# A change to a kernel

A Trainium2 kernel in raw Bass. Each change is traced through the code before it is run; then its result is given, and at the end why.

## The inputs

From the reference program:

~~~python
kernel_name = 'mk_seq_preln_d1_jaxref_r8_92be91'
_drawn_inputs = setup_inputs
def setup_inputs(seed: int=0):
    np.random.seed(seed)
    _w = jnp.asarray
    def _L0_attn_setup():
        import jax, jax.numpy as jnp
        import numpy as np
        B, L, D = (2, 256, 256)
        H, HK = (32, 8)
        HD = D // H
        W = 128
        key = jax.random.key(seed)
        ks = jax.random.split(key, 5)
        s = 1.0 / np.sqrt(D).astype(np.float32)
        return {'x': jax.random.normal(ks[0], (B, L, D), jnp.float32), 'wq': jax.random.normal(ks[1], (D, D), jnp.float32) * s, 'wk': jax.random.normal(ks[2], (D, HK * HD), jnp.float32) * s, 'wv': jax.random.normal(ks[3], (D, HK * HD), jnp.float32) * s, 'wo': jax.random.normal(ks[4], (D, D), jnp.float32) * s}
    _L0_attn_in = _L0_attn_setup()
    def _L0_ffn_setup():
        import jax, jax.numpy as jnp
        import numpy as np
        E, TOPK, H, I, NSH = (8, 2, 256, 640, 2)
        B, S = (2, 128)
        key = jax.random.key(seed)
        ks = jax.random.split(key, 8)
        sc = 0.02
        return {'x': jax.random.normal(ks[0], (B, S, H), dtype=jnp.float32), 'w_router': jax.random.normal(ks[1], (E, H), dtype=jnp.float32), 'wg': jax.random.normal(ks[2], (E, I, H), dtype=jnp.float32) * sc, 'wu': jax.random.normal(ks[3], (E, I, H), dtype=jnp.float32) * sc, 'wd': jax.random.normal(ks[4], (E, H, I), dtype=jnp.float32) * sc, 'sg': jax.random.normal(ks[5], (NSH, I, H), dtype=jnp.float32) * sc, 'su': jax.random.normal(ks[6], (NSH, I, H), dtype=jnp.float32) * sc, 'sd': jax.random.normal(ks[7], (NSH, H, I), dtype=jnp.float32) * sc}
    _L0_ffn_in = _L0_ffn_setup()
    _d = {'L0_attn_x': _L0_attn_in['x'], 'L0_attn_wq': _L0_attn_in['wq'], 'L0_attn_wk': _L0_attn_in['wk'], 'L0_attn_wv': _L0_attn_in['wv'], 'L0_attn_wo': _L0_attn_in['wo'], 'L0_ffn_w_router': _L0_ffn_in['w_router'], 'L0_ffn_wg': _L0_ffn_in['wg'], 'L0_ffn_wu': _L0_ffn_in['wu'], 'L0_ffn_wd': _L0_ffn_in['wd'], 'L0_ffn_sg': _L0_ffn_in['sg'], 'L0_ffn_su': _L0_ffn_in['su'], 'L0_ffn_sd': _L0_ffn_in['sd']}
    _x0 = _d['L0_attn_x']
    _d['L0_attn_x'] = jax.random.normal(jax.random.fold_in(jax.random.key(seed), 1), (2, 1024, 256), dtype=_x0.dtype)
    del _x0
    return _d
def setup_inputs(seed=0):
    import zlib
    import numpy as np
    out = dict(_drawn_inputs(seed))
    spreads = {}
    factors = {'L0_ffn_w_router': 3.41, 'L0_ffn_wg': 2.991, 'L0_ffn_wu': 2.963, 'L0_ffn_wd': 2.961}
    for name, (base, spread) in spreads.items():
        noise = np.random.default_rng([zlib.crc32(name.encode()), seed]).standard_normal(out[name].shape)
        drawn = base * np.exp(spread * noise) if base else spread * noise
        out[name] = jnp.asarray(drawn.astype(out[name].dtype))
    for name, factor in factors.items():
        out[name] = (out[name] * factor).astype(out[name].dtype)
    return out
~~~

## The kernel

This version passes the check below. Parts that the changes do not touch are left out, as marked.

~~~python
from contextlib import ExitStack
import numpy as np
import concourse.bass as bass
from concourse import mybir
P = 128
B, L, D = 2, 1024, 256
T = B * L
NT = T // P
H, KV, HD = 32, 8, 8
REP = H // KV
BAND = 128
E, TOPK, I, NSH = 8, 2, 640, 2
KD = D // P
KI = I // P
NC = 4
CT = T // NC
# ... lines 17 to 22 left out
BOUNDED = 40.0
ROUNDING = 1.02
TWO_ONES = 1.0 + 0x3F80 / 2.0 ** 23
PARTS = 3
# ... lines 27 to 31 left out
HALF = P // 2
assert PAIR_ROWS + FIRST_PART <= HALF
# ... lines 34 to 36 left out
assert KI * D == BW
# ... lines 38 to 50 left out
FIRST = 1
# ... lines 52 to 73 left out
def exponentials():
    plain = iter([(PLAIN, a, kt) for a in range(QP) for kt in plain_of(a)])
    special = {j: (kind, a, None) for kind, where in ((MIXED, MIXED_AT), (MERGED, MERGED_AT)) for a, j in enumerate(where)}
    return [special[j] if j in special else next(plain) for j in range(len(special) + sum(len(plain_of(a)) for a in range(QP)))]
EXPS = exponentials()
# ... lines 79 to 94 left out
def issue_order():
    order = [e for products, _ in TURNS for e in products if isinstance(e, int)]
# ... lines 97 to 99 left out
ISSUE = issue_order()
ISSUE_NO = {e: i for i, e in enumerate(ISSUE)}
def buffers():
    buf = {}
    for i, e in enumerate(ISSUE):
# ... lines 105 to 133 left out
def value_order():
    order = [v for back in range(2) for _, values in TURNS for v in values if len(v) == 2 + back]
    order = [unit(*v[0:2]) for v in order]
    assert sorted(order) == list(range(UNITS))
    return {k: i for i, k in enumerate(order)}
# ... lines 139 to 142 left out
NMERGE = 2 * QP
def masks_before(k):
    a, kt = UNIT[k]
    m = 3 + 4 * (a - 1)
    if kt in plain_of(a):
        return None
    if a == 0:
        return {source_of(0): 2, own_of(0): 3}[k]
    return {below_of(a): m + 2, source_of(a): m + 3, own_of(a): m + 4}[k]
STEPS = NSH * KI
XT_BANK = (4, 6, 6, 6)
FIRST_O = (6, 2 * BUF[NEXP - 3])
TURN = {1: -1, 2: 6, 3: 13}
def turned(step, after):
# ... lines 157 to 162 stand in the diff
    k_scr = nc.dram_tensor("k_scr", [PARTS, NG * HD, L], BF16).ap()
    shift_scr = nc.dram_tensor("shift_scr", [NG, SHIFT_ROWS, REP * KT, P], BF16).ap()
    w_scr = nc.dram_tensor("w_scr", [E * BLOCKS, P, 2, BW], F32).ap()
    o_scr = nc.dram_tensor("o_scr", [QC, NG, REP, 2 * HD, CT], F32).ap()
    xn_scr = nc.dram_tensor("xn_scr", [T + P, D], F32).ap()
    ctx = ExitStack()
    with ctx:
        def sb(name, shape, dt=F32):
            return ctx.enter_context(nc.sbuf_tensor(name, shape, dt))[tuple(slice(None) for _ in shape)]
        def sem(name):
            return ctx.enter_context(nc.semaphore(name))
        xres = sb("xres", [P, NT, D])
        ident = sb("ident", [P, P])
        stats = sb("stats", [P, TPC, 6])
# ... lines 177 to 191 left out
        column = sb("column", [P, P])
# ... lines 193 to 206 left out
        before = sb("before", [P, P], BF16)
# ... lines 208 to 215 left out
        def at(name, shape, dt, word):
            return nc.alloc_sbuf_tensor_at(name, shape, dt, offset=start + 4 * word)[tuple(slice(None) for _ in shape)]
# ... lines 218 to 224 left out
        parts = at("parts", [P, 2, 3, PARTS, CT], BF16, 0)
# ... lines 226 to 278 left out
        kst = carve(2 * L // 2).bitcast(BF16).rearrange("p (s k) -> p s k", s=2)
# ... lines 280 to 284 left out
        norm_row = carve(6)
# ... lines 286 to 295 left out
        hidT = x2_words[:, 4 * D:4 * D + 2 * 2 * I].rearrange("p (s w k t) -> p s w k t", s=2, w=2, k=KI)
# ... lines 297 to 300 left out
        ps = ctx.enter_context(nc.psum_tensor("ps", [P, 8, 512], F32))[:, :, :]
# ... lines 302 to 321 left out
        c_xlo, s_hi, s_split, e_xlo, e_hThi, r_pos, r_pos_hot, r_place = (sem(n) for n in (
            "c_xlo", "s_hi", "s_split", "e_xlo", "e_hThi", "r_pos", "r_pos_hot", "r_place"))
        s_gu, s_act, s_hid, s_down, s_out = (sem(n) for n in ("s_gu", "s_act", "s_hid", "s_down", "s_out"))
        e_in = [sem("e_in0"), sem("e_in1")]
        e_tx, e_xT, e_gu, e_act, e_hid, e_th, e_hT, e_mm, e_y = (sem(n) for n in (
            "e_tx", "e_xT", "e_gu", "e_act", "e_hid", "e_th", "e_hT", "e_mm", "e_y"))
# ... lines 328 to 331 left out
        shift_low, shift_high = sem("shift_low"), sem("shift_high")
# ... lines 333 to 337 left out
        a_sq, a_norm, u_norm, u_top, u_root, u_row, u_flag = (sem(n) for n in (
            "a_sq", "a_norm", "u_norm", "u_top", "u_root", "u_row", "u_flag"))
        u_shift, u_step, a_normax = sem("u_shift"), sem("u_step"), sem("a_normax")
# ... lines 341 to 353 left out
        def layernorm(eng, src, dst, base, n0, xn_done, round_, sums=True):
# ... lines 355 to 369 left out
            for t in range(TPC):
                last = nc.vector.tensor_scalar(dst(t), src(t), meanvar[:, t, 0:1], rstd[:, t:t + 1],
                                               ALU.subtract, ALU.mult)
# ... lines 373 to 391 left out
        def store_parts(eng, c):
            b, qc = divmod(c, QC)
            for m in range(3):
# ... lines 395 to 397 left out
                eng.dma_start(rows.rearrange("a r t -> r a t"), parts[0:r, qc, m, :, :]).then_inc(qk_stored[qc], 16)
        @block.sync
        def _(sp):
# ... lines 401 to 404 left out
            for one in (*qk_stored, m_scores, shift_stored, *o_stored, c_proj, c_kept, m_shift, s_hid, s_out, e_xT,
                        e_hid, e_hT, e_y, e_xlo, e_mm, *w_stored, a_vsb, a_normax, c_lsb):
# ... lines 407 to 424 left out
            def load_stack(n, s):
                for half in range(2):
                    x0, r0 = half * (REP // 2 * L), half * HALF + FIRST_PART
                    for r, m in enumerate(PARTNERS):
# ... lines 429 to 431 left out
                        sp.dma_start(kst[r0:r0 + m * HD, s, :],
# ... lines 433 to 446 left out
            def load_shift(n, s, landed):
                for half in range(2):
                    r0, n0 = half * HALF + 1, half * (REP // 2 * KT)
# ... lines 450 to 567 left out
        def _(pool):
# ... lines 569 to 578 left out
            for p, rows in enumerate((xn_scr, out)):
                pool.dma_start(rows[T:T + P, :], zero).then_inc(e_added[p], 16)
            step(nc.gpsimd.memset(headsum[:, :, :], 1.0))
            for w, rows in enumerate((REP * HD, HD)):
# ... lines 583 to 599 left out
            nc.gpsimd.iota(column[:, :], [[1, P]], base=0, channel_multiplier=0,
# ... lines 601 to 607 left out
            nc.gpsimd.iota(prio[:, :, :], [[0, NT], [-1, E]], base=E, channel_multiplier=0,
                           allow_small_or_imprecise_dtypes=True).then_inc(const, 1)
            pool.wait_ge(a_xn, 2)
            step(nc.gpsimd.memset(vaug[:, :, :, :], 0.0))
            nc.gpsimd.memset(vaug[:, :, :, HD:2 * HD], 1.0).then_inc(vaug_ready, 1)
            pool.wait_ge(vaug_ready, 1)
            nc.gpsimd.memset(kst[:, :, :].bitcast(F32), TWO_ONES).then_inc(const, 1)
            pool.wait_ge(qst_zero, 1)
            pool.wait_ge(const, N_CONST)
            for half in range(2):
                pool.dma_start(qst[half * HALF:half * HALF + 1, :, :, :], kst[8 + 2 * half:10 + 2 * half, :, :]) \
                    .then_inc(qst_ones, 16)
            pool.wait_ge(a_xn, NC)
            for side, own in enumerate((True, False)):
                step(nc.gpsimd.memset(keep[:, side, :], 1.0))
# ... lines 623 to 629 stand in the diff
                                         base=(KT - 1) * P, pattern=[[-1, wide]], channel_multiplier=1))
            nc.gpsimd.affine_select(out=bandmask[:, :], in_=bandmask[:, :], compare_op=ALU.is_ge, fill=0.0,
                                    base=BAND - (KT - 1) * P, pattern=[[1, wide]], channel_multiplier=-1) \
                .then_inc(band_ready, 1)
            def keep_part(dst, src, own):
                nc.gpsimd.affine_select(
                    out=dst, in_=src, compare_op=ALU.is_ge if own else ALU.is_gt, fill=0.0, base=0,
                    pattern=[[0, REP], [-1 if own else 1, P]], channel_multiplier=1 if own else -1).then_inc(masked, 1)
            def exp_done(n, e):
                wait_apart(pool, s_free, n * NEXP + (BUFS + e + 1))
            def mask_pair(n, a):
                left, right = slice(0, P), slice(P, QW)
                both, own = prob[:, SLOT[source_of(a)]], prob[:, SLOT[own_of(a)]]
                exp_done(n, MERGED_AT[a])
# ... lines 644 to 700 left out
        def _(act):
# ... lines 702 to 705 left out
            def xT1_out(c):
                act.wait_ge(a_tp, c + 1)
                for k in range(KD if c else 1):
                    nc.scalar.copy(x1T[:, c % 2, k, :], ps[:, k, :]).then_inc(a_xT, 1)
            def first_parts(c, between):
# ... lines 711 to 713 left out
                def first(m):
                    act.wait_ge(a_proj, c * 3 + m + 1)
                    nc.scalar.copy(parts[0:rows(m), qc, m, 0, :], ps[0:rows(m), 2 + m, :]).then_inc(a_p0, 1)
                    if m == 2:
                        between()
                    act.wait_ge(a_p0, c * 3 + m + 1)
                    nc.scalar.activation(squares[0:rows(m), qc, m, :], parts[0:rows(m), qc, m, 0, :], ACT.Square) \
                        .then_inc(a_sq, 1)
                def second(m):
                    act.wait_ge(a_rem, c * 3 + m + 1)
                    nc.scalar.copy(parts[0:rows(m), qc, m, 1, :], rem[0:rows(m), qc, m, :]).then_inc(a_p1, 1)
# ... lines 725 to 733 left out
            def values_out(c):
# ... lines 735 to 737 left out
                nc.scalar.copy(vaug[:, b * KV:(b + 1) * KV, qc * TPC:(qc + 1) * TPC, 0:HD],
                               ps[:, 5, 0:TPC * KV * HD].rearrange("p (t g d) -> p g t d", t=TPC, g=KV)).then_inc(a_vsb, 1)
            act.dma_start(xres[:, TPC // 2:TPC, :], x[TPC // 2 * P:TPC * P, :].rearrange("(t p) d -> p t d", p=P)) \
                .then_inc(x_in[0], 16)
            for dst, w in ((wq_sb, wq), (wk_sb, wk), (wv_sb, wv), (wo_sb, wo), (wr_sb, wr)):
                act.dma_start(dst, w.rearrange("(k p) n -> p k n", p=P)).then_inc(wq_in if w is wq else w_in, 16)
            root(1)
            xT1_out(0)
            root(2)
            for c in range(NC):
                first_parts(c, (lambda: xT1_out(c + 1)) if c + 1 < NC else (lambda: None))
                if c + 2 < NC:
                    root(c + 3)
                values_out(c)
            act.wait_ge(u_top, 1)
            nc.scalar.activation(norm_row[0:1, 3:4], norm_row[0:1, 2:3], ACT.Sqrt).then_inc(u_root, 1)
            act.wait_ge(const, N_CONST)
# ... lines 755 to 761 stand in the diff
                first = (SLOT[k0] * REP * 2 + side0) * P
                apart_by = (SLOT[k1] * REP * 2 + side1) * P - first
                flat = prob.rearrange("p c h q -> p (c h q)")[:, first:first + 2 * apart_by]
                return flat.rearrange("p (s x) -> p s x", s=2)[:, :, 0:REP * QW] \
                    .rearrange("p s (h y) -> p h s y", y=QW)[:, :, :, 0:P]
            act.sem_inc(p_free, UNITS)
            for n in range(NG):
                for e, (kind, a, kt) in enumerate(EXPS):
                    for k in slots_written(e):
                        back, v = tenant_before(k)
                        act.wait_ge(p_free, n * UNITS + (UNITS * (1 - back) + VALUE_NO[v] + 1))
                    if kind == MERGED:
                        act.wait_ge(merged, n * NMERGE + (2 * a + 2))
                    else:
# ... lines 776 to 791 left out
            def x2_out(c):
                act.wait_ge(c_tp, c + 1)
                for k in range(KD):
                    nc.scalar.copy(x2T[:, 0, k, ds(c * CT, CT)], ps[:, XT_BANK[c] + k, :]).then_inc(c_xT, 1)
                act.dma_start(xn_scr[ds(c * CT, CT), :].rearrange("(t p) d -> p t d", p=P), xnc if c else xnc_first) \
                    .then_inc(c_kept, 16)
            def shared(c):
                for q in range(STEPS):
# ... lines 800 to 804 left out
                    nc.scalar.copy(hsh[:, q % HR, 0, :], hsf[:, q % 2, :]).then_inc(s_hi, 1)
# ... lines 806 to 816 left out
            def xT_out(j, p):
                act.wait_ge(e_tx, j + 1)
                nc.scalar.copy(xsT[:, p, 0], ps[:, 7, 0:D].rearrange("p (k t) -> p k t", k=KD)).then_inc(e_xT, 1)
            def hT_out(j, p):
                act.wait_ge(e_th, j + 1)
                nc.scalar.copy(hidT[:, p, 0].rearrange("p k t -> p (k t)"),
                               ps[:, 4:6, :].rearrange("p b n -> p (b n)")[:, 0:I]).then_inc(e_hThi, 1)
            def gate(j, p):
                act.wait_ge(e_gu, j + 1)
                nc.scalar.activation(gact[:, p, :], ps[:, 0:3, :].rearrange("p b n -> p (b n)")[:, 0:I], ACT.Silu) \
                    .then_inc(e_act, 1)
            xT_out(0, 0)
            xT_out(1, 1)
            gate(0, 0)
            def pair(i):
                for p in range(2):
                    j = i * 2 + p
                    hT_out(j, p)
                    gate(j + 1, 1 - p)
                    xT_out(j + 2, p)
            act.wait_ge(r_tiles, 5)
# ... lines 838 to 844 stand in the diff
            dve.sem_inc(a_p1, 3)
            dve.sem_inc(acc_free, 2)
            dve.sem_inc(y_free, 1)
            nc.vector.memset(squares[KV * HD:P, :, 2, :], 0.0).then_inc(first_const, 1)
            nc.vector.memset(qst[:, :, :, :].bitcast(F32), 0.0).then_inc(qst_zero, 1)
            def rows_of(c, t):
                return xres[:, c * TPC + t, :]
            def row_stats(c, tiles):
                if 0 in tiles:
                    dve.wait_ge(x_in[c], 16 if c else 32)
                for t in tiles:
                    nc.vector.bn_stats(stats[:, t, :], rows_of(c, t)).then_inc(dve_step, 1)
            def row_variances(c):
                for t in range(TPC):
                    wait_apart(dve, dve_step, c * A_LN + t + 1)
# ... lines 860 to 862 left out
            def rows_out(c):
# ... lines 864 to 866 left out
                for t in range(TPC):
                    nc.vector.tensor_scalar(xn1[:, c % 2, t, :], rows_of(c, t), meanvar[:, t, 0:1], rstd[:, t:t + 1],
                                            ALU.subtract, ALU.mult).then_inc(a_xn if t == TPC - 1 else dve_step, 1)
            def last_parts(c, ahead):
                qc = c % QC
                rows = lambda m: P if m < 2 else KV * HD
                def left_over(m):
                    r = rows(m)
                    dve.wait_ge(a_p0, c * 3 + m + 1)
                    nc.vector.tensor_tensor(rem[0:r, qc, m, :], ps[0:r, 2 + m, :], parts[0:r, qc, m, 0, :],
                                            ALU.subtract).then_inc(a_rem, 1)
# ... lines 878 to 881 left out
                def third(m):
                    r = rows(m)
                    dve.wait_ge(a_p1, c * 3 + (m + 1 + 3))
                    nc.vector.tensor_tensor(parts[0:r, qc, m, 2, :], rem[0:r, qc, m, :], parts[0:r, qc, m, 1, :],
                                            ALU.subtract).then_inc(a_p2, 1)
# ... lines 887 to 909 left out
            dve.wait_ge(a_tp, 1)
            nc.vector.tensor_copy(x1T[:, 0, 1, :], ps[:, 1, :]).then_inc(a_xT, 1)
            row_stats(1, range(TPC))
            row_variances(1)
            rows_out(1)
            for c in range(NC):
                last_parts(c, c + 2 < NC)
            dve.wait_ge(a_p2, NC * 3)
            dve.wait_ge(const, N_CONST)
            dve.wait_ge(u_row, 1)
            nc.vector.reduce_max(norm_row[0:1, 0:1], ps[0:1, 7, 0:64], AX)
            nc.vector.reduce_max(norm_row[0:1, 1:2], ps[0:1, 7, 64:96], AX).then_inc(u_step, 1)
            dve.wait_ge(u_step, 1)
            nc.vector.tensor_tensor(norm_row[0:1, 2:3], norm_row[0:1, 0:1], norm_row[0:1, 1:2], ALU.mult) \
                .then_inc(u_step, 1)
# ... lines 925 to 940 stand in the diff
                dve.wait_ge(band_ready, 1)
                with dve.Fori(0, NG) as g:
                    for q in range(REP * KT):
                        wait_apart(dve, m_scores, g * (REP * KT) + (q + 1) + FIRST)
                        w0 = (KT - 1 - q % KT) * P
                        nc.vector.tensor_tensor_reduce(
                            out=maxjunk[:, q % 2, :], in0=ps[:, 2 * (q % 2):2 * (q % 2) + 2, :].rearrange("p b n -> p (b n)"),
                            in1=bandmask[:, w0:w0 + L], scale=1.0, scalar=-3.0e38, op0=ALU.add, op1=ALU.max,
                            accum_out=rowmax[:, q:q + 1]).then_inc(m_free, 1)
                    dve.wait_ge(m_t, g + 1)
                    dve.wait_ge(shift_stored, g * 16 + (32 + FIRST))
                    nc.vector.tensor_scalar(shift[0:REP * KT, 0, :], ps[0:REP * KT, 7, 0:P], -1.0, None, ALU.mult) \
                        .then_inc(m_step, 1)
                    dve.wait_ge(m_step, g + 1)
                    nc.vector.scalar_tensor_tensor(out=shift[0:REP * KT, 1, :], in0=ps[0:REP * KT, 7, 0:P], scalar=-1.0,
                                                   in1=shift[0:REP * KT, 0, :], op0=ALU.mult, op1=ALU.subtract) \
# ... lines 957 to 964 left out
            def merge_pair(g, a):
                sides = slice(0 if a else 1, 2)
                for bank in range(2):
                    if bank == 0:
                        wait_apart(dve, s_ready, g * NEXP + (ISSUE_NO[MERGED_AT[a]] + 1))
                    wait_apart(dve, x_ready, g * NMERGE + (2 * a + bank + 1))
                    into = ps[:, 2 * BUF[MERGED_AT[a]] + bank, :].rearrange("p (h s q) -> p h s q", h=2, s=2)[:, :, sides, :]
# ... lines 972 to 974 left out
            def split(n, p, into, stored):
# ... lines 976 to 980 left out
                nc.vector.tensor_tensor(lo, raw[:, p, :], hi.bitcast(F32), ALU.subtract).then_inc(w_split, 1)
# ... lines 982 to 1050 left out
            def xT_copy(c):
# ... lines 1052 to 1054 left out
                nc.vector.tensor_tensor(x2T[:, 1, :, ds(c * CT, CT)], turned_rows,
                                        x2T[:, 0, :, ds(c * CT, CT)].bitcast(F32), ALU.subtract).then_inc(c_xlo, 1)
# ... lines 1057 to 1064 left out
                    for c in turned(step, i):
                        invert(c, i)
                for c in turned(step, 3):
                    normalize(c)
                for c in turned(step, 5):
                    new_rows(c)
                for c in turned(step, 7):
                    xT_copy(c)
                if step == 0:
                    logits_out(0)
                for c in turned(step, 9):
                    logits_out(c)
            def shared(c, between):
                for q in range(STEPS):
                    step = c * STEPS + q
# ... lines 1080 to 1096 stand in the diff
            merge_pair(NG - 1, 2)
            acc_out(NG - 1, 0)
            merge_pair(NG - 1, 3)
            add_first(0)
            add_first(1)
            first_rows()
            acc_out(NG - 1, 1)
            xT_copy(0)
            ahead_of(-1)
            base += NC * C_DVE - TPC
            count = [base]
            def link(ins):
                count[0] += 1
                ins.then_inc(dve_step, 1)
                dve.wait_ge(dve_step, count[0])
# ... lines 1112 to 1132 left out
            def weigh():
# ... lines 1134 to 1137 left out
                for k, w in enumerate((w1, w2)):
                    link(nc.vector.tensor_copy(w_parts[:, k, 0, :], w))
                    link(nc.vector.tensor_tensor(w_parts[:, k, 1, :], w, w_parts[:, k, 0, :].bitcast(F32), ALU.subtract))
# ... lines 1141 to 1153 left out
            def count_rows_last():
                scan_rows(0, (4, 8))
                link(nc.vector.tensor_tensor(pre, scan[0], total, ALU.subtract))
# ... lines 1157 to 1163 left out
            def count_tiles_last():
# ... lines 1165 to 1171 left out
                link(nc.vector.tensor_tensor(first_slot, ends, ntile, ALU.subtract))
                link(nc.vector.tensor_scalar(first_slot, first_slot, float(P), None, ALU.mult))
            def place():
                rank = ps[:, 6, 0:NT * E].rearrange("p (t e) -> p t e", t=NT)
                link(nc.vector.tensor_tensor(pre, pre, first_slot.unsqueeze(1).to_broadcast([P, NT, E]), ALU.add))
                nc.vector.tensor_tensor(pre, pre, rank, ALU.add).then_inc(r_place, 1)
                dve.wait_ge(r_place, 1)
                for slot, one in ((slot0, first), (slot1, second)):
                    link(nc.vector.tensor_tensor(eq, pre, one, ALU.mult))
                    link(nc.vector.reduce_sum(slot, eq, AX))
            def tiles_first():
                link(nc.vector.tensor_tensor(cmp, ends.unsqueeze(1).to_broadcast([P, NTILE, E]),
                                             steps[:, :].unsqueeze(2).to_broadcast([P, NTILE, E]), ALU.is_le))
                link(nc.vector.reduce_sum(tile_ef[:, :], cmp, AX))
                link(nc.vector.tensor_tensor(tile_first[:, 1:], tile_ef[:, 1:], tile_ef[:, 0:NTILE - 1], ALU.not_equal))
                nc.vector.scalar_tensor_tensor(out=tile_after[:, :], in0=tile_first[:, :], scalar=16.0, in1=adds_before[:, :],
                                               op0=ALU.mult, op1=ALU.add).then_inc(r_tiles, 1)
                link(nc.vector.tensor_scalar(tile_ef[:, :], tile_ef[:, :], float(E - 1), None, ALU.min))
                nc.vector.tensor_scalar(tile_need[:, :], tile_ef[:, :], 1.0, None, ALU.add).then_inc(r_tiles, 1)
                nc.vector.tensor_copy(tile_end[:, :], ends).then_inc(r_tiles, 1)
                link(nc.vector.tensor_scalar(slot_f[:, :], steps[:, :], 2.0, ends[:, E - 1:E], ALU.mult, ALU.is_lt))
                link(nc.vector.reduce_sum(pair_f, slot_f[:, :], AX))
                nc.vector.tensor_scalar(last_pairs[:, :], pair_f, -2.0, None, ALU.add).then_inc(r_tiles, 1)
# ... lines 1195 to 1202 left out
            def slot_rows(k):
                slot, tile_no, hot = (slot0, slot1)[k], wsum, tile_hot[k]
                over_tiles = lambda v, n: v.unsqueeze(2).to_broadcast([P, NT, n])
                link(nc.vector.tensor_copy(slot_no[:, :], slot))
                link(nc.vector.tensor_scalar(slot_no[:, :], slot_no[:, :], P.bit_length() - 1, None, ALU.arith_shift_right))
                link(nc.vector.tensor_copy(tile_no, slot_no[:, :]))
                nc.vector.scalar_tensor_tensor(out=slot, in0=tile_no, scalar=-float(P), in1=slot, op0=ALU.mult, op1=ALU.add) \
# ... lines 1210 to 1220 left out
            def place_rows(k):
                dve.wait_ge(r_pos, k + 1)
                nc.vector.tensor_tensor(pos_hot[k], column[:, :].unsqueeze(1).unsqueeze(1).to_broadcast([P, NT // TPC, TPC, P]),
# ... lines 1224 to 1226 left out
            def slot_table():
                dve.wait_ge(r_table, TOPK)
                link(nc.vector.tensor_copy(slot_w[:, :], ps[:, 6, NTILE:2 * NTILE]))
                link(nc.vector.tensor_tensor(slot_w[:, :], slot_w[:, :], ps[:, 6, 2 * NTILE:3 * NTILE], ALU.add))
                link(nc.vector.tensor_scalar(slot_f[:, :], ps[:, 6, 0:NTILE], 0.0, None, ALU.is_equal))
                link(nc.vector.tensor_tensor(slot_f[:, :], slot_f[:, :], row_no[:, :], ALU.mult))
                link(nc.vector.tensor_tensor(slot_f[:, :], slot_f[:, :], ps[:, 6, 0:NTILE], ALU.add))
                nc.vector.tensor_scalar(slot_to[:, :], slot_f[:, :], float(T), None, ALU.add).then_inc(r_index, 1)
                nc.vector.tensor_scalar(slot_from[:, :], ps[:, 6, 0:NTILE], float(T), None, ALU.add).then_inc(r_index, 1)
            def routing(step):
                if step == 24:
                    score_all()
                    select_first()
                if step == 25:
                    select_second()
                if step == 26:
                    weigh()
                if step == 27:
                    count_rows_first()
                    count_rows_last()
# ... lines 1247 to 1254 stand in the diff
                    slot_rows(0)
                    tiles_last()
                if step == 32:
                    slot_values(0)
                if step == 33:
                    place_rows(0)
                if step == 34:
                    slot_rows(1)
                if step == 35:
# ... lines 1264 to 1271 stand in the diff
                                        ps[:, 0:3, :].rearrange("p b n -> p (b n)")[:, I:2 * I], ALU.mult) \
                    .then_inc(e_hid, 1)
            def xT_low(j, p):
                dve.wait_ge(e_xT, j + 1 + FIRST)
                nc.vector.tensor_tensor(xsT[:, p, 1], ps[:, 7, 0:D].rearrange("p (k t) -> p k t", k=KD),
                                        xsT[:, p, 0].bitcast(F32), ALU.subtract).then_inc(e_xlo, 1)
            def hT_low(j, p):
                dve.wait_ge(e_hThi, j + 1)
                nc.vector.tensor_tensor(hidT[:, p, 1].rearrange("p k t -> p (k t)"),
                                        ps[:, 4:6, :].rearrange("p b n -> p (b n)")[:, 0:I],
                                        hidT[:, p, 0].rearrange("p k t -> p (k t)").bitcast(F32), ALU.subtract) \
                    .then_inc(e_hT, 1)
            def y_out(j, p):
                dve.wait_ge(e_mm, j + 1 + FIRST)
                wait_apart(dve, y_free, j + 1)
                nc.vector.tensor_scalar(ysb[:, p, :], ps[:, 6, 0:D], slot_w[:, ds(j, 1)], None, ALU.mult).then_inc(e_y, 1)
            for c in range(NC):
                shared(c, routing)
            xT_low(1, 1)
            up(0, 0)
            def routed_pair(i):
                for p in range(2):
                    j = i * 2 + p
                    hT_low(j, p)
                    xT_low(j + 2, p)
                    up(j + 1, 1 - p)
                    y_out(j, p)
            j = for_pairs(dve, 1, routed_pair) * 2 + 2
# ... lines 1300 to 1306 stand in the diff
            def transpose_x(c):
                pe.wait_ge(a_xn, c + 1)
                for k in range(KD):
                    for t in range(TPC):
                        last = nc.tensor.transpose(ps[:, k, t * P:(t + 1) * P], xn1[:, c % 2, t, k * P:(k + 1) * P],
                                                   ident[:, :])
                last.then_inc(a_tp, 1)
            def idle_turns(bank, n):
                for _ in range(n):
                    nc.tensor.transpose(ps[:, bank, 0:P], ident[:, :], ident[:, :])
            pe.wait_ge(ident_ready, 1)
            idle_turns(7, 30)
            transpose_x(0)
            idle_turns(7, 4)
            pe.wait_ge(first_const, N_FIRST)
# ... lines 1322 to 1347 left out
                        last = nc.tensor.matmul(ps[32 * m:32 * m + 32, 6, :], headsum[:, m // 2, :],
                                                squares[:, c % QC, m, :], start=True, stop=True)
                    last.then_inc(a_norm, 1)
                if c < NC - 1:
                    value_rows(range(TPC)).then_inc(a_v, 1)
                    squared_norms()
                else:
                    value_rows(range(TPC // 2))
                    squared_norms()
                    value_rows(range(TPC // 2, TPC)).then_inc(a_v, 1)
            pe.wait_ge(u_norm, 1)
            nc.tensor.transpose(ps[0:1, 7, 0:96], norm[0:96, :], ident[0:96, 0:96]).then_inc(u_row, 1)
            pe.wait_ge(u_flag, 2)
            pe.wait_ge(ones_ready, 1)
            nc.tensor.matmul(ps[:, 7, 128:129], ones_row[0:1, :], norm_row[0:1, 5:6], start=True, stop=True) \
# ... lines 1363 to 1370 stand in the diff
                        for qt in range(KT):
                            q = h * KT + qt
                            pe.wait_ge(m_free, n * (REP * KT) + (q + 1))
                            for half in range(2):
                                last = nc.tensor.matmul(ps[:, 2 * (q % 2) + half, :], gqst[0:ROWS, h, qt * P:(qt + 1) * P],
                                                        gkst[0:ROWS, half * 512:(half + 1) * 512], start=True, stop=True)
                            last.then_inc(m_scores, 1)
                    pe.wait_ge(m_free, n * (REP * KT) + (REP * KT + 2))
                    pe.wait_ge(m_shift, n + FIRST)
                    nc.tensor.transpose(ps[0:REP * KT, 7, 0:P], rowmax[:, :], ident[:, :]).then_inc(m_t, 1)
                pe.wait_ge(m_shift, NG + FIRST)
                pe.wait_ge(shift_in, 64)
            def score(s, bank, half, place, qt, tiles, kt):
                r0 = half * HALF
                return nc.tensor.matmul(
                    ps[:, bank, :].rearrange("p (h q) -> p h q", h=2)[:, :, place * P:(place + tiles) * P],
                    kst[r0:r0 + HALF, s, kt * P:(kt + 1) * P], qst[r0:r0 + HALF, s, :, qt * P:(qt + tiles) * P],
# ... lines 1388 to 1444 left out
            def turn_of(n, s, turn, t, before, after):
                products_of(n, s, turn, t, after)
                values_of(n, s, turn, t, before)
            def group(n, s, turn):
                for t in range(1, len(TURNS)):
                    turn_of(n, s, turn, t, True, True)
                turn_of(n + 1, 1 - s, turn + s, 0, True, True)
            pe.wait_ge(qst_ones, 32)
            for i in range(AHEAD):
                kind, _, kt = EXPS[ISSUE[i]]
                assert kind == PLAIN
                pe.wait_ge(shift_low, 1 if kt < KT // 2 else 2)
                pe.wait_ge(shift_high, 1 if kt < KT // 2 else 2)
                scores(0, 0, 0, i)
# ... lines 1459 to 1466 stand in the diff
            group(NG - 2, 0, NG // 2 - 1)
            def project(c, tiles):
                for t in tiles:
                    bank = 6 + t // 2 if c else FIRST_O[t // 2]
                    for k in range(KD):
                        last = nc.tensor.matmul(ps[:, bank, t % 2 * D:(t % 2 + 1) * D],
                                                numer[:, k, t * P:(t + 1) * P], wo_sb[:, k, :],
                                                start=(k == 0), stop=(k == KD - 1))
                    if t % 2:
                        last.then_inc(c_proj, 1)
            LAST_MERGE = max(t for t, (products, _) in enumerate(TURNS) if (QP - 1, 1) in products)
            last = (NG - 1, 1, NG // 2 - 1)
            for t in range(1, LAST_MERGE + 2):
                turn_of(*last, t, True, False)
# ... lines 1481 to 1524 left out
            def shared_up(c, q):
                pe.wait_ge(s_hid, c * STEPS + max(q - 1, 0) + FIRST)
                for half in range(2):
                    o = half * I + (q % KI) * P
                    for w, v in UP_PRODUCTS:
                        if q == 0 and half == 0 and v:
                            pe.wait_ge(c_xlo, c + 1)
                        for k in range(KD):
                            last = nc.tensor.matmul(ps[:, 2 * (q % 2) + half, :], wr_all[:, q // KI, k, w, o:o + P],
# ... lines 1534 to 1536 left out
            def shared_down(c, q):
# ... lines 1538 to 1540 left out
                o = (q % KI) * D
                for t in range(TPC):
                    for w, v in PRODUCTS:
                        last = nc.tensor.matmul(ps[:, 4 + t // 2, t % 2 * D:(t % 2 + 1) * D],
                                                hsh[:, q % HR, v, t * P:(t + 1) * P], wr_all[:, q // KI, 2, w, o:o + D],
# ... lines 1546 to 1557 left out
                last.then_inc(e_tx, 1)
            PIECES = [(n0, min(512, 2 * I - n0)) for n0 in range(0, 2 * I, 512)]
            def slot_tile(j):
                return pe.value_load(tile_slot[0:1, ds(j, 1)], min_val=0, max_val=WSLOTS - 1)
            def routed_up_first(j, p, slot, later=True):
                pe.wait_ge(e_xlo, j + 1 + FIRST)
                if later:
                    pe.wait_ge(e_act, j)
                routed_up(p, slot, PIECES[0:1])
            def routed_up(p, slot, pieces):
                for n0, n in pieces:
                    for k in range(KD):
                        for w, v in PRODUCTS:
                            last = nc.tensor.matmul(ps[:, n0 // 512, 0:n], xsT[:, p, v, k, :],
                                                    wr_all[:, ds(slot, 1), k, w, n0:n0 + n].rearrange("p o n -> p (o n)"),
                                                    start=(k == 0 and w + v == 0),
                                                    stop=(k == KD - 1 and (w, v) == PRODUCTS[-1]))
                return last
            def routed_hT(j, p):
                pe.wait_ge(e_hid, j + 1 + FIRST)
                pe.wait_ge(e_hT, j + FIRST)
                for k in range(KI):
# ... lines 1580 to 1589 stand in the diff
                                                start=(k == 0 and w + v == 0),
                                                stop=(k == KI - 1 and (w, v) == PRODUCTS[-1]))
                last.then_inc(e_mm, 1)
            def routed_rest(j, p, slot_next, half_next, between=lambda: None):
                routed_hT(j, p)
                slot_next = slot_next()
                routed_up(1 - p, slot_next, PIECES[1:2])
                loaded = between()
                routed_up(1 - p, slot_next, PIECES[2:]).then_inc(e_gu, 1)
                if half_next is not None:
                    routed_xT(j + 2, p, half_next)
                return slot_next, loaded
            def shared(c):
                pe.wait_ge(c_xT, (c + 1) * KD)
                for q in range(STEPS):
# ... lines 1605 to 1615 left out
                    if step in TABLE_STEPS:
                        slot_products(TABLE_STEPS.index(step))
# ... lines 1618 to 1631 left out
                shared(c)
            slot = slot_tile(0)
            routed_up_first(0, 0, slot, later=False)
            routed_up(0, slot, PIECES[1:]).then_inc(e_gu, 1)
            routed_up_first(1, 1, slot_tile(1))
            def pair_of_tiles(i):
                j = i * 2
                slot_1, (slot_0, slot_2) = routed_rest(j, 0, lambda: slot_tile(j + 1), i + 1,
                                                       lambda: (slot_tile(j), slot_tile(j + 2)))
                routed_down(j, 0, slot_0)
                routed_up_first(j + 2, 0, slot_2)
                _, slot_3 = routed_rest(j + 1, 1, lambda: slot_2, i + 1, lambda: slot_tile(j + 3))
                routed_down(j + 1, 1, slot_1)
                routed_up_first(j + 3, 1, slot_3)
            pe.wait_ge(s_out, NC * TPC + FIRST)
            j = for_pairs(pe, 1, pair_of_tiles, True) * 2 + 2
# ... lines 1648 to 1654 stand in the diff
    from concourse.bass_utils import run_bass_kernel_spmd
    def expert_layout(gate, up, down):
        n = gate.shape[0]
        g = gate.transpose(0, 2, 1).reshape(n, KD, P, 1, I)
        u = up.transpose(0, 2, 1).reshape(n, KD, P, 1, I)
        gu = np.concatenate([g, u], axis=3).reshape(n, KD, P, BW)
        d = down.transpose(0, 2, 1).reshape(n, KI, P, D).transpose(0, 2, 1, 3).reshape(n, 1, P, BW)
        return np.concatenate([gu, d], axis=1).reshape(n * BLOCKS, P, BW)
    a = {k[3:]: np.asarray(v) for k, v in inputs.items()}
    arrays = {
        "x": a["attn_x"].reshape(T, D),
        "wq": a["attn_wq"].reshape(D, KV, REP, HD).transpose(0, 1, 3, 2).reshape(D, D),
         "wk": a["attn_wk"], "wv": a["attn_wv"], "wo": a["attn_wo"],
        "w_router": a["ffn_w_router"].T,
# ... lines 1669 to 1678 left out
~~~

## The check

Each version is built for the chip and then run in the instruction-level simulator with its race detector on. The run must end, and the outputs must be finite and agree with the reference within bounds. A version can fail by a data race, a semaphore race, a deadlock, NaN or inf, wrong values, a read of memory that it has not written, or a refusal by the build. The simulator fills memory that was never written with NaN and refuses most reads of bytes that still belong to an earlier tile.

## Change 1, to the kernel above

~~~diff
--- before.py
+++ after.py
@@ -157,6 +157,7 @@
     return [c for c, x in TURN.items() if step == x + after]
 EXP_STEP, RANK_STEP, TABLE_STEPS = 23, 27, (36, 37)
 HOT = 3
+LAST_PARTS = ((0, 2), (2, KI))
 CONST_ROW = ((0, 0, L // 2), (0, L // 2, L), (1, 0, L))
 def build(nc, x, wq, wk, wv, wo, wr, wexp, wsh, out):
     q_scr = nc.dram_tensor("q_scr", [PARTS, NG, HD, REP * L], BF16).ap()
@@ -623,7 +624,7 @@
                 nc.gpsimd.affine_select(out=keep[:, side, :], in_=keep[:, side, :], compare_op=ALU.is_ge if own else ALU.is_gt, fill=0.0,
                                         base=0, pattern=[[-1 if own else 1, P]], channel_multiplier=1 if own else -1) \
                     .then_inc(keep_ready, 1)
-            pool.wait_ge(shift_low, 3)
+            pool.wait_ge(shift_low, 4)
             wide = (2 * KT - 1) * P
             step(nc.gpsimd.memset(bandmask[:, :], MASKED))
             step(nc.gpsimd.affine_select(out=bandmask[:, :], in_=bandmask[:, :], compare_op=ALU.is_gt, fill=0.0,
@@ -755,7 +756,7 @@
             act.wait_ge(ones_ready, 1)
             nc.scalar.activation(exp_of_one[0:1, :], ones_row[0:1, 0:1], ACT.Exp)
             act.wait_ge(u_shift, 1)
-            for s, k0, k1 in CONST_ROW:
+            for s, k0, k1 in CONST_ROW[0:2]:
                 nc.scalar.copy(kst[HALF:HALF + 1, s, k0:k1], ps[HALF:HALF + 1, 7, 128:129].to_broadcast([1, k1 - k0])) \
                     .then_inc(shift_high, 1)
             def probs_of(k0, side0, k1, side1):
@@ -838,7 +839,10 @@
             j = for_pairs(act, 1, pair) * 2 + 2
             hT_out(j, 0)
             gate(j + 1, 1)
-            hT_out(j + 1, 1)
+            act.wait_ge(e_th, j + 2)
+            for k0, k1 in LAST_PARTS:
+                nc.scalar.copy(hidT[:, 1, 0, k0:k1].rearrange("p k t -> p (k t)"),
+                               ps[:, 4:6, :].rearrange("p b n -> p (b n)")[:, k0 * P:k1 * P]).then_inc(e_hThi, 1)
         @block.vector
         def _(dve):
             dve.sem_inc(m_free, 2)
@@ -925,16 +929,19 @@
             dve.wait_ge(u_step, 2)
             nc.vector.tensor_scalar(norm_row[0:1, 2:3], norm_row[0:1, 2:3], SCALE * SCALE * ROUNDING, 1e30,
                                     ALU.mult, ALU.min).then_inc(u_top, 1)
-            dve.wait_ge(u_root, 1)
-            nc.vector.tensor_scalar(norm_row[0:1, 4:5], norm_row[0:1, 3:4], BOUNDED, None, ALU.is_le).then_inc(u_step, 1)
+            dve.wait_ge(u_top, 1)
+            nc.vector.tensor_scalar(norm_row[0:1, 4:5], norm_row[0:1, 2:3], BOUNDED * BOUNDED, None, ALU.is_le).then_inc(u_step, 1)
             dve.wait_ge(u_step, 3)
             nc.vector.tensor_scalar(flag[0:1, :], norm_row[0:1, 4:5], -1.0, 1.0, ALU.mult, ALU.add).then_inc(u_flag, 1)
+            dve.wait_ge(u_root, 1)
             nc.vector.scalar_tensor_tensor(out=norm_row[0:1, 5:6], in0=norm_row[0:1, 3:4], scalar=-1.0 / SCALE,
                                            in1=norm_row[0:1, 4:5], op0=ALU.mult, op1=ALU.mult).then_inc(u_flag, 1)
             dve.wait_ge(u_shift, 1)
             for s, k0, k1 in CONST_ROW:
                 nc.vector.tensor_copy(kst[0:1, s, k0:k1], ps[0:1, 7, 128:129].to_broadcast([1, k1 - k0])) \
                     .then_inc(shift_low, 1)
+            dve.wait_ge(shift_high, 2)
+            nc.vector.tensor_copy(kst[HALF:HALF + 1, 1, :], kst[HALF:HALF + 1, 0, :]).then_inc(shift_low, 1)
             base = NC * A_DVE
             dve.wait_ge(u_flag, 2)
             with dve.If(dve.value_load(flag[0:1, 0:1], min_val=0, max_val=1) > 0):
@@ -1080,17 +1087,21 @@
                     dve.wait_ge(s_act, step + 1)
                     nc.vector.tensor_tensor(hsf[:, q % 2, :], gsh[:, q % 2, :], ps[:, 2 * (q % 2) + 1, :], ALU.mult) \
                         .then_inc(s_hid, 1)
+                    between(step)
                     dve.wait_ge(s_hi, step + 1)
                     nc.vector.tensor_tensor(hsh[:, q % HR, 1, :], hsf[:, q % 2, :], hsh[:, q % HR, 0, :].bitcast(F32),
                                             ALU.subtract).then_inc(s_split, 1)
                     ahead_of(step)
-                    between(step)
+                    if step == TABLE_STEPS[-1]:
+                        slot_table()
                 if c == NC - 1:
                     xT_low(0, 0)
                 dve.wait_ge(s_down, c + 1)
                 for t in range(TPC):
                     nc.vector.tensor_tensor(x_rows(c, t), x_rows(c, t), ps[:, 4 + t // 2, t % 2 * D:(t % 2 + 1) * D],
                                             ALU.add).then_inc(s_out, 1)
+                if c == NC - 2:
+                    tiles_first()
             merge_pair(NG - 1, 1)
             invert(0, INVERT - 1)
             normalize(0)
@@ -1247,8 +1258,6 @@
                 if step == 28:
                     count_tiles_first()
                     count_tiles_last()
-                if step == 29:
-                    tiles_first()
                 if step == 30:
                     place()
                 if step == 31:
@@ -1264,8 +1273,6 @@
                     slot_values(1)
                 if step == 36:
                     place_rows(1)
-                if step == 37:
-                    slot_table()
             def up(j, p):
                 dve.wait_ge(e_act, j + 1)
                 nc.vector.tensor_tensor(hid[:, p, :], gact[:, p, :],
@@ -1300,7 +1307,12 @@
             hT_low(j, 0)
             up(j + 1, 1)
             y_out(j, 0)
-            hT_low(j + 1, 1)
+            for i, (k0, k1) in enumerate(LAST_PARTS):
+                dve.wait_ge(e_hThi, j + 2 + i)
+                nc.vector.tensor_tensor(hidT[:, 1, 1, k0:k1].rearrange("p k t -> p (k t)"),
+                                        ps[:, 4:6, :].rearrange("p b n -> p (b n)")[:, k0 * P:k1 * P],
+                                        hidT[:, 1, 0, k0:k1].rearrange("p k t -> p (k t)").bitcast(F32), ALU.subtract) \
+                    .then_inc(e_hT, 1)
             y_out(j + 1, 1)
         @block.tensor
         def _(pe):
@@ -1363,8 +1375,8 @@
                 .then_inc(u_shift, 1)
             pe.wait_ge(a_p2, NC * 3)
             with pe.If(pe.value_load(flag[0:1, 0:1], min_val=0, max_val=1) > 0):
-                pe.wait_ge(shift_low, 3)
-                pe.wait_ge(shift_high, 3)
+                pe.wait_ge(shift_low, 4)
+                pe.wait_ge(shift_high, 2)
                 with pe.Fori(0, NG) as n:
                     pe.wait_ge(m_in, n * STACK_IN + STACK_IN)
                     for h in range(REP):
@@ -1459,8 +1471,7 @@
             pe.wait_ge(shift_low, 2)
             pe.wait_ge(shift_high, 2)
             turn_of(0, 0, 0, 0, False, True)
-            pe.wait_ge(shift_low, 3)
-            pe.wait_ge(shift_high, 3)
+            pe.wait_ge(shift_low, 4)
             with pe.Fori(0, NG // 2 - 1) as it:
                 group(it * 2, 0, it)
                 group(it * 2 + 1, 1, it)
@@ -1580,10 +1591,12 @@
                     last = nc.tensor.transpose(ps[:, 4 + k // 4, k % 4 * P:(k % 4 + 1) * P],
                                                hid[:, p, k * P:(k + 1) * P], ident[:, :])
                 last.then_inc(e_th, 1)
-            def routed_down(j, p, slot):
-                pe.wait_ge(e_hT, j + 1 + FIRST)
+            def routed_down(j, p, slot, parts=((0, KI),)):
                 pe.wait_ge(e_y, j + FIRST)
+                starts = {k0: i for i, (k0, _) in enumerate(parts)}
                 for k in range(KI):
+                    if k in starts:
+                        pe.wait_ge(e_hT, j + (starts[k] + 1 + FIRST))
                     for w, v in PRODUCTS:
                         last = nc.tensor.matmul(ps[:, 6, 0:D], hidT[:, p, v, k, :],
                                                 wr_all[:, ds(slot, 1), 2, w, k * D:(k + 1) * D].rearrange("p o n -> p (o n)"),
@@ -1648,7 +1661,7 @@
             slot_1, slot_0 = routed_rest(j, 0, lambda: slot_tile(j + 1), None, lambda: slot_tile(j))
             routed_down(j, 0, slot_0)
             routed_hT(j + 1, 1)
-            routed_down(j + 1, 1, slot_1)
+            routed_down(j + 1, 1, slot_1, LAST_PARTS)
 _OUT = ((B, L, D), "float32")
 def kernel(**inputs):
     import concourse.bacc as bacc
~~~

### Trace

1. The hunks, in order.
- `LAST_PARTS = ((0, 2), (2, KI))` is added.
- Pool's wait before the `bandmask` memset moves from `shift_low` 3 to 4.
- ScalarE copies only `CONST_ROW[0:2]` into `kst` row 64, so `shift_high` totals 2.
- ScalarE's last `hT_out` becomes two copies from banks 4 and 5, each with an `e_hThi` increment.
- VectorE compares `norm_row[2]` with 1600 instead of the root with 40, and waits `u_root` later.
- VectorE waits `shift_high` 2, copies `kst[64, 1, :]` from `kst[64, 0, :]`, and makes the fourth `shift_low` increment.
- `between(step)` moves ahead of the `s_hi` wait. `slot_table` follows `ahead_of(37)`, and `tiles_first` follows c = 2.
- The old calls at steps 29 and 37 go.
- VectorE's last `hT_low` is split in two.
- PE waits become `shift_low` 4 and `shift_high` 2.
- `routed_down` waits `e_hT` at each part's start, and the last call passes `LAST_PARTS`.

2. Can the new norm test give a different flag or read too early? The clamp writes `norm_row[0:1, 2:3]` with `u_top` + 1, and VectorE now waits `u_top` 1, so the read follows completion. ScalarE reads the same word and writes only word 3. The compare goes to word 4 with `u_step` reaching 3, which is waited before `flag` is written. Word 5 reads word 3 after `u_root` 1 and word 4 after `u_step` 3. The values are nonnegative, so root ≤ 40 and square ≤ 1600 agree apart from rounding at the threshold. The 1e30 clamp stays above both.

3. Does the moved `u_root` wait make a cycle? ScalarE needs only `u_top` for the root. VectorE then gives `u_flag` 2, PE gives `u_shift` 1, and ScalarE makes two copies giving `shift_high` 2. VectorE makes three copies, then waits `shift_high` 2. ScalarE waits for nothing later from VectorE there; `const` and `ones_ready` come from setup. No cycle.

4. Is row 64 of `kst` complete before use? ScalarE fills s = 0 columns 0:512 and 512:1024. VectorE's wait for 2 covers both, and its copy fills s = 1, columns 0:1024. The earlier `TWO_ONES` memset is ordered by VectorE's `const` wait. The `qst_ones` DMAs read rows 8 to 11, not 64. The copy has one SBUF input, starting in the same quadrant as its output, so the two-input rule does not enter.

5. Which PE reads precede the fourth increment? Products ahead use s = 0 and wait values 1 or 2. `turn_of(0, 0, 0, 0, ...)` also uses s = 0, with both semaphores at 2. Group 0's final call names `1 - s` = 1, and lies behind `shift_low` 4. The `If` branch waits 4 and 2. The three VectorE row-0 copies increment first in order, so early thresholds cannot be met by the new one. Removing the `shift_high` 3 waits leaves no printed wait unreachable.

6. Does moving `between` disturb counts? `STEPS` is 10, so c = 2 ends at step 29. `tiles_first` ran at 29 and still precedes `place` at 30. `link` increases `count[0]` while emitting program order, so its waits remain matched. `TURN` places the last `logits_out` at 13 + 9 = 22, while routing starts at 24, so the swap of `between` and `ahead_of` does not mix these streams on the printed lines.

7. Can `between(step)` now wait for something behind `s_split(step)`? The visible external candidate is `r_table`, waited by `slot_table`. PE issues the second table product at 37, and this function stays after step 37's split, where it was. `place` waits `r_place`, which VectorE itself increments on the preceding line. At step 30 VectorE has already seen `s_act` 31. `r_pos` in `place_rows(0)` is incremented in a left-out line, probably in `slot_rows`; its producer cannot be confirmed. Some waits of the other routing functions are also left out. On visible lines no cycle forms.

8. Does later `tiles_first` block c = 2? It now follows `s_down` 3 and four `s_out` increments. PE's printed use of `tile_slot` begins after all shared work. `ends` comes from step 28, and no printed line rewrites it before `place` reads `first_slot`. The move only delays `r_tiles`.

9. The final tile's semaphores: say loop exit gives j = 20. ScalarE waits `e_th` 22 and adds to `e_hThi`, which goes 21, 22, 23. VectorE waits 22, then 23. With the initial `FIRST`, `e_hT` stands at 22 after tile 20 and goes to 23, then 24. PE's call with 21 waits 21 + 2 = 23 at k = 0 and 21 + 3 = 24 at k = 2. The ordinary call has starts {0: 0} and its old threshold. Swapping the `e_y` and `e_hT` waits adds no dependency: neither producer needs this product.

10. Do the parts cover every word? Part 0 covers k = 0, 1 and PSUM words 0:256. Part 1 covers k = 2, 3, 4 and words 256:640, which is bank 4 words 256:512 and bank 5 words 0:128. High and low writes cover the same 640 words. PE's k = 1 needs only part 0, and the accumulator in bank 6 stays open while it waits. No other group enters bank 6 meanwhile.

11. Can the two readers meet in one bank? After `e_hThi` 22 VectorE reads bank 4 words 0:256, while ScalarE reads bank 4 words 256:512 on all partitions. Nothing orders these reads. The Trainium skill, PSUM page, says that two engines reading one bank × quadrant together also collide on hardware. Bytes are disjoint and neither access writes, so no data dependence is violated. The check names unordered accesses and bank conflicts but does not state whether two reads count. This stays open as a hardware hazard and the main risk.

12. Do legality and space hold? ScalarE and VectorE may read PSUM, outputs are SBUF, and each VectorE subtract has one PSUM and one SBUF input. No buffer is added.

13. Values, counts and waits close. What remains is the bank 4 read pair, a failure only if the detector treats read against read as a conflict, and left-out routing waits. A pass is forecast, with B as the leading alternative. The riskiest other new access is PE's s = 1 read of row 64, closed by `pe.wait_ge(shift_low, 4)`.

Verdict before the run: it passes the check (chance of passing: 73 in 100).

### Result

The version failed with a data race.

~~~text
PsumBankConflict: PSUM bank conflict (core 0): DVE READ(ps) and the earlier Activation READ(ps) both use PSUM bank 4, partitions 0-31, and nothing orders them: the earlier instruction is Activation instruction #731 and engine DVE is only synchronized with Activation instructions through #730.
Prior Instruction I-3384 : ACT TensorCopy out=[dt.float32r@x2T_51_set+2560:[[8192, 128], [1, 384]]] in=[dt.float32@ps_set+2304:[[4096, 128], [1, 384]]]  update:S[e_hThi]++1
Current Instruction I-5010 : DVE TensorTensor wait:S[e_hThi]>=R[DVE_tmp_4995] out=[dt.float32r@x2T_51_set+2944:[[8192, 128], [1, 256]]] in=[dt.float32@ps_set+2048:[[4096, 128], [1, 256]], dt.float32@x2T_51_set+2304:[[8192, 128], [1, 256]]] op=AluOpType.subtract  update:S[e_hT]++1
~~~

## Trying a fix

Step 11 found this pair: DVE's `ps_set+2048`, 256 words, is bank 4 words 0:256; Activation's `ps_set+2304`, 384 words, spans bank 4 words 256:512 and bank 5 words 0:128. `LAST_PARTS` must split at the bank boundary, k = 4, for both engines and `routed_down`.

~~~diff
--- before.py
+++ after.py
@@ -158,5 +158,5 @@
 EXP_STEP, RANK_STEP, TABLE_STEPS = 23, 27, (36, 37)
 HOT = 3
-LAST_PARTS = ((0, 2), (2, KI))
+LAST_PARTS = ((0, 4), (4, KI))
 CONST_ROW = ((0, 0, L // 2), (0, L // 2, L), (1, 0, L))
 def build(nc, x, wq, wk, wv, wo, wr, wexp, wsh, out):
~~~

Part 0 becomes exactly bank 4 and part 1 lies in bank 5, so ScalarE's second copy no longer meets VectorE's first subtraction, and VectorE's second waits for that copy. There are still two increments per semaphore; PE now waits at k = 0 and k = 4, covering the same 640 words. No space is added. What remains is a fault hidden by the first, perhaps in left-out routing waits, or a value bound not yet compared; a pass is likely. Chance of passing: 90 in 100.

The patched version passed the check.

The pass confirms that no PSUM conflict or value error remains in this check; the patched version was not run on a chip. The patch cures the fault. It gives up some overlap: PE's product at k = 0 now awaits four blocks instead of two. "must split at the bank boundary" is too strong: making VectorE's first subtraction wait for both copies would also order the reads.

## Why change 1 failed

By the message and the Trainium skill's PSUM page, two engines may not use one bank × quadrant at once, reads against reads and disjoint columns included. A chip would be harmed where the reads overlap in time: the page measured ScalarE read with VectorE read raising `PSUM_COLLISION` with wrong data. Before change 1, one whole-tile copy preceded the single increment awaited by `hT_low`.

The trace in hindsight. Step 11 found the exact pair and wrote "Nothing orders these reads." It then treated the absence of a write as reducing this to an open hardware hazard, because the check "does not state whether two reads count". That was assumed, not settled. Step 11 also says that the check names bank conflicts, which is false: its text lists a data race and does not mention PSUM banks. The PSUM page cited in that same step counts reads against reads, whatever the columns. Step 13 repeated the condition and forecast a pass.

Step 10 had already placed the part boundary inside bank 4, and step 9 had counted the early increment, so both were on paper before the run.

The recounts in step 9 hold: with `FIRST` 1, `e_hT` goes 22, 23, 24 against waits 23 and 24, taking j = 20 as an example.

To carry over. When a PSUM evacuation shared by ScalarE and VectorE is split into parts with an increment each, check that every part boundary falls on a bank boundary, or that a wait orders the two engines' accesses to the bank × quadrant that the parts share, since two unordered reads there conflict even at disjoint columns.
